# A change to a kernel

A Trainium2 kernel in raw Bass. Each change is traced through the code before it is run; then its result is given, and at the end why.

## The inputs

From the reference program:

~~~python
kernel_name = 'mk_decoder_preln_d1_seqx_r8_a13c59'
~~~

The reference program's inputs, by name, type and shape:

~~~text
x: float32 [4, 256, 256]
itok_BxS_13_99985: int32 [4, 256]
ctx_2048: float32 [4, 256, 256]
L0_attn_wq_codes: float32 [256, 2048]
L0_attn_wq_scales: float32 [8, 2048]
L0_attn_bq: float32 [2048]
L0_attn_wk_codes: float32 [256, 2048]
L0_attn_wk_scales: float32 [8, 2048]
L0_attn_bk: float32 [2048]
L0_attn_wv_codes: float32 [256, 2048]
L0_attn_wv_scales: float32 [8, 2048]
L0_attn_bv: float32 [2048]
L0_attn_wo_codes: float32 [2048, 256]
L0_attn_wo_scales: float32 [64, 256]
L0_attn_bo: float32 [256]
L0_ffn_router_w: float32 [32, 256]
L0_ffn_bias: float32 [32]
L0_ffn_w_gate: float32 [32, 256, 128]
L0_ffn_w_up: float32 [32, 256, 128]
L0_ffn_w_down: float32 [32, 128, 256]
L0_ffn_sw_gate: float32 [256, 128]
L0_ffn_sw_up: float32 [256, 128]
L0_ffn_sw_down: float32 [128, 256]
~~~

## The kernel

This version passes the check below. Parts that the changes do not touch are left out, as marked.

~~~python
from contextlib import ExitStack
import concourse.bass as bass
from concourse import mybir
F32 = mybir.dt.float32
F32R = mybir.dt.float32r
F16 = mybir.dt.float16
BF16 = mybir.dt.bfloat16
U32 = mybir.dt.uint32
I32 = mybir.dt.int32
ALU = mybir.AluOpType
ACT = mybir.ActivationFunctionType
AX = mybir.AxisListType
P = 128
T = 1024
D = 256
NT = T // P
KT = D // P
B, S = 4, 256
H, HD = 16, 128
FEAT = H * HD
QB = 32
G = H // 2
PAIRS = 2 * B
SCALE = float(HD) ** -0.5
EPS = 1e-5
NROUTE = 4
VOCAB = 12500
HALF = 512
NH = T // HALF
NE, TOPK, FI = 32, 4, 128
SLOTS = 128
TILES = (T * TOPK + NE * (SLOTS - 1)) // SLOTS + 1
STEPS = 8
TRIPS = TILES // STEPS
LAST = 2
PACK = 4
assert TRIPS * STEPS == TILES == 64 and STEPS == 2 * PACK
CH = TOPK * NT
EW = 3 * D
Q, K, V, W = 0, 1, 2, 3
H0, VC, H1, WC = 0, 1, 2, 3
def wait(eng, sem, value):
    if isinstance(value, int) and value <= 0:
        return
    eng.wait_ge(sem, value)
def apart(eng):
    eng.nop(nofuse=True)
# ... lines 48 to 56 left out
    def tile(t):
        if first and t[0] == "w":
            return ("ctx", None, 0, t[3])
        return None if last and t[0] == "next" else t
    return [[tile(t) for t in slot] for slot in s]
PREP_SLOTS = {1: H0, 5: VC, 6: H1, 7: WC}
TURN, ATTEND = 2, 3
DRAIN = ATTEND
PRO_TILES = [("next", Q, 0, 0), ("next", K, 0, 0), ("next", Q, 0, 1), ("next", K, 0, 1)]
# ... lines 66 to 83 left out
    def of_slot(self, i, place):
        if i < 0:
            return [] if self.first else [(("prev", K, 0, 1), None, 1, False)]
        return [(t, number, pos, s >= PAIRS) for s, t, number, pos, at in self.tiles if s == i and at == place]
    def pair(self, i):
        return self.g * PAIRS + i
    def qk_count(self, t):
        kind, m, hp, half = t
        at = {(Q, 0): 0, (K, 0): 1, (Q, 1): 2, (K, 1): 3}[(m, half)] + 1
        if kind == "next":
            return self.g * 8 + 8 + at
        if kind == "prev":
            return self.g * 8 + at
        return self.g * 8 + 4 + at
    def v_count(self, n):
        return self.g * 4 + n + 1
    def w_done_count(self, b, final):
        return (self.g * 4 if final else (self.g - 1) * 4) + b + 2
# ... lines 102 to 115 left out
    def w_tile_number(self, b):
        for s, t, number, pos, place in self.tiles:
            if t[0] == "w" and t[3] == b and s < PAIRS:
                return number
    def weights(self, chunk, ahead):
        if ahead == 0 and self.first and chunk != WC:
            return {H0: 1, H1: 2, VC: 3}[chunk]
        base = self.g * 4 + 3 if (ahead or chunk == WC) else (self.g - 1) * 4 + 3
        return base + {H0: 1, VC: 2, H1: 3, WC: 4}[chunk] - (3 if (self.last and chunk == WC and not ahead) else 0)
def over_groups(eng, body):
    body(Plan(0))
    with eng.Fori(1, G - 1) as g:
        body(Plan(g))
    body(Plan(G - 1))
def decoder_layer(nc, a, out):
    ctx = ExitStack()
    with ctx:
        def sb(name, shape, dt=F32):
            return ctx.enter_context(nc.sbuf_tensor(name, shape, dt))
        def sem(name):
            return ctx.enter_context(nc.semaphore(name))
        bank = [ctx.enter_context(nc.psum_tensor(f"bank{n}", [P, HALF], F32)) for n in range(8)]
        bS, bP, bO, bJ = bank[0:2], bank[2:4], bank[4:6], bank[6:8]
        Z_BANKS = bank[2:6]
        ENDS = [bank[0:2], bank[6:8]]
# ... lines 141 to 156 left out
        before = sb("before", [P, P], BF16)
        upto = sb("upto", [NE, NE], BF16)
        ones = sb("ones", [P, P], BF16)
# ... lines 160 to 188 left out
        xg_at = nc.sbuf_base
# ... lines 190 to 200 left out
        arena_end = nc.sbuf_base
        cursor = [arena_at]
        def later(name, shape, dt=F32):
            n = {F32: 4, I32: 4, U32: 4, F16: 2, BF16: 2}[dt]
            for m in shape[1:]:
                n *= m
            t = nc.alloc_sbuf_tensor_at(name, shape, dt, offset=cursor[0])
            cursor[0] += -(-n // 32) * 32
            assert cursor[0] <= arena_end
            return t
# ... lines 211 to 223 left out
        member = later("member", [P, NT, NE], BF16)
# ... lines 225 to 227 left out
        tiles_b = later("tiles_b", [NE, P], BF16)
        end_e = later("end_e", [NE, 1])
        past = later("past", [NE, TILES], BF16)
        expert = later("expert", [1, TILES])
        column_of = later("column_of", [1, TILES], I32)
        used = later("used", [1, 1], I32)
        base = later("base", [P, NE])
        place = later("place", [P, NE, NT])
        slot_f = later("slot_f", [P, TOPK, NT])
        slot_i = later("slot_i", [P, TOPK, NT], I32)
        part_i = later("part_i", [P, 2, CH], I32)
        part_h = later("part_h", [P, 2, CH], F16)
        one_hot_at = cursor[0]
        in_tile = later("in_tile", [P, TILES, CH], F16)
        in_slot = later("in_slot", [P, SLOTS, CH], F16)
        gain = later("gain", [P, TOPK, NT])
        gsum = later("gsum", [P, NT])
        source = later("source", [P, TILES], I32)
        src = later("src", [P, STEPS], I32)
        cursor_end = cursor[0]
        cursor[0] = many_at
        xT = later("xT", [P, 2, D])
        xg = later("xg", [P, STEPS, D])
        ysb = later("ysb", [P, STEPS, D])
        assert LAST == 2 and one_hot_at + STEPS * D * 4 <= cursor_end
        xg_last = [nc.alloc_sbuf_tensor_at(f"xg_last{n}", [P, STEPS, D], F32, offset=at)
                   for n, at in enumerate((xg_at, one_hot_at))]
        gact = x_in[:, :, :].rearrange("p (a t) d -> p a (t d)", a=4)
        gm = prob[:, :, :, :].rearrange("p a q k -> p a (q k)")
        gu_hi = pT_hi[:, :, :, :].rearrange("p a q k -> p a (q k)")
        gu_lo = pT_lo[:, :, :, :].rearrange("p a q k -> p a (q k)")
        zeros = sb("zeros", [1, P], BF16)
        d_x = [sem(f"d_x{half}") for half in range(2)]
        d_b, d_bo, d_ids, d_cw = sem("d_b"), sem("d_bo"), sem("d_ids"), sem("d_cw")
        d_w = [sem(f"d_w{c}") for c in range(4)]
        d_out = sem("d_out")
# ... lines 264 to 292 left out
        t_r, a_r, v_r = sem("t_r"), sem("a_r"), sem("v_r")
        t_gu, a_s, v_h = sem("t_gu"), sem("a_s"), sem("v_h")
        t_hT, a_hT, t_dn = sem("t_hT"), sem("a_hT"), sem("t_dn")
        v_sh, a_y = sem("v_sh"), sem("a_y")
        t_x, v_x = sem("t_x"), sem("v_x")
        d_g = [sem(f"d_g{u}") for u in range(STEPS)]
        d_y = [sem(f"d_y{u}") for u in range(STEPS)]
# ... lines 300 to 304 left out
        bX, bG, bH, bY = bank[0:2], bank[2:4], bank[4:6], bank[6:8]
        SH = NT
        h_dram = nc.dram_tensor("h_dram", (T, D), F32, kind="Internal").ap()
        y_dram = nc.dram_tensor("y_dram", (TILES * SLOTS, D), F32, kind="Internal").ap()
# ... lines 309 to 314 left out
            def spread(rows):
                return rows.unsqueeze(1).to_broadcast([rows.shape[0], QB, rows.shape[1]])
# ... lines 317 to 333 left out
                dst_c = st_c[c][:, :, :].rearrange("p (h n) e -> p h (n e)", h=2)
                dst_s = st_s[c][:, :, :].rearrange("p (h n) e -> p h (n e)", h=2)
                eng.dma_start(dst_c, wo_codes[:, bass.ds(g * 2, 2), :]).then_inc(d_w[c], 16)
                for hp in range(2):
                    eng.dma_start(dst_s[:, hp, :],
                                  spread(a["wo_scales"][bass.ds(g * 8 + hp * 4, 4), :])).then_inc(d_w[c], 16)
        DMAS = {H0: 6, VC: 3, H1: 6, WC: 3}
        HT = NT // 2
        LN_STEPS = 2 * HT + 1 + 5 + HT
        R_MEMBER, R_TILES, R_PAST, R_EXPERT, R_HOT, R_SOURCE = 1, 2, 3, 4, 5, 6
        BEHIND = 3
        RSTEPS = 2 * NROUTE * KT
        def routed(n):
            return n // (NROUTE * KT), n // KT % NROUTE, n % KT
        block = ctx.enter_context(nc.Block())
        @block.sync
        def _(sp):
            def load_x(eng, half):
                ts = slice(half * HT, (half + 1) * HT)
                eng.dma_start(x_in[:, ts, :], x_rows[:, ts, :]).then_inc(d_x[half], 16)
# ... lines 354 to 370 left out
            def reload(g, chunks):
                for c in chunks:
                    sp.wait_ge(p_wl, g * 4 + 3 + {H0: 1, VC: 2, H1: 3, WC: 4}[c])
                    load_chunk(sp, c, g + (1 if c == WC else 2))
# ... lines 375 to 382 left out
            EB = NE // 4
            for q in range(4):
# ... lines 385 to 389 left out
                for t in range(KT):
                    sp.dma_start(gu[:, :, t, 0:FI], gate[:, :, t, :]).then_inc(d_m, 16)
                    sp.dma_start(gu[:, :, t, FI:2 * FI], up[:, :, t, :]).then_inc(d_m, 16)
                sp.dma_start(moe_w[:, es, 2 * D:EW], down).then_inc(d_m, 16)
            for half in range(2):
                ts = slice(half * HT, (half + 1) * HT)
                sp.wait_ge(v_ln, (4 + half + 1) * LN_STEPS)
                sp.dma_start(h_dram.rearrange("(t p) d -> p t d", p=P)[:, ts, :], h_row[:, ts, :]).then_inc(d_h, 16)
            sp.wait_ge(d_spare, 16 * (TILES * SLOTS // T - TOPK))
            for u in range(STEPS):
                sp.sem_inc(d_y[u], 16)
            def store(it):
                for u in range(STEPS):
                    sp.wait_ge(a_y, it * STEPS + u + 1)
                    sp.dma_start(y_dram[bass.ds((it * STEPS + u) * SLOTS, SLOTS), :], ysb[:, u, :]).then_inc(d_y[u], 16)
            with sp.Fori(0, TRIPS) as it:
                store(it)
            for t in range(0, NT, 2):
                sp.wait_ge(v_cmb, (t + 2) * TOPK)
                sp.dma_start(out_rows[:, t:t + 2, :], x_acc[:, t:t + 2, :]).then_inc(d_out, 16)
            sp.wait_ge(d_out, 16 * (NT // 2))
        @block.gpsimd
        def _(pool):
            def prep(c, wm, load_count, free=None):
                wait(pool, d_w[c], load_count)
                pool.tensor_tensor(st_c[c][:, :, :], st_c[c][:, :, :], st_s[c][:, :, :], ALU.mult).then_inc(p_wm, 1)
                wait(pool, p_wm, wm)
                wait(pool, a_wh, wm)
                pool.tensor_tensor(w_lo[c][:, :, :], st_c[c][:, :, :], w_hi[c][:, :, :], ALU.subtract).then_inc(p_wl, 1)
            pool.memset(ident[:, :], 0.0).then_inc(p_const, 1)
            pool.memset(zeros[:, :], 0.0).then_inc(p_const, 1)
            pool.wait_ge(p_const, 2)
            pool.affine_select(out=ident[:, :], in_=ident[:, :], compare_op=ALU.not_equal, fill=1.0,
                               base=0, pattern=[[-1, P]], channel_multiplier=1).then_inc(p_const, 1)
            for n, nm in enumerate(("bq", "bk", "bv")):
                pool.dma_start(b_rows[n * H:(n + 1) * H, :], a[nm].rearrange("(h d) -> h d", d=HD)).then_inc(d_b, 16)
            for n, c in enumerate((H0, H1, VC)):
                prep(c, n + 1, 16 * DMAS[c])
            def add_bias():
                for half in range(2):
                    pool.wait_ge(d_x[half], 16)
                pool.wait_ge(d_bo, 16)
                pool.tensor_tensor(x_acc[:, :, :], x_in[:, :, :],
                                   bo_b[:, :].unsqueeze(1).to_broadcast([P, NT, D]), ALU.add).then_inc(v_w, 1)
            def masks():
                pool.wait_ge(d_ids, 16)
                per = VOCAB // NROUTE
                for e in range(NROUTE):
                    pool.tensor_scalar(mask[:, e, :], ids[:, :], float(per * e) if e else float(per), None,
                                       ALU.is_ge if e else ALU.is_lt).then_inc(p_mask, 1)
                pool.wait_ge(p_mask, NROUTE)
                for e in range(1, NROUTE - 1):
                    pool.tensor_tensor(mask[:, e, :], mask[:, e, :], mask[:, e + 1, :], ALU.subtract).then_inc(p_mask, 1)
            def constants():
                pool.iota(iota_t[:, :], pattern=[[1, TILES]], base=0, channel_multiplier=0,
                          allow_small_or_imprecise_dtypes=True).then_inc(p_const, 1)
                pool.iota(iota_f[:, :], pattern=[[SLOTS, NT]], base=0, channel_multiplier=0,
                          allow_small_or_imprecise_dtypes=True).then_inc(p_const, 1)
                pool.memset(ones[:, :], 1.0).then_inc(p_const, 1)
                for i in range(PACK):
                    pool.memset(powers[:, :, i:i + 1], float(NE ** i)).then_inc(p_const, 1)
                pool.wait_ge(p_const, 6 + PACK)
                pool.affine_select(out=before[:, :], in_=ones[:, :], compare_op=ALU.is_gt, fill=0.0,
                                   base=0, pattern=[[1, P]], channel_multiplier=-1).then_inc(p_const, 1)
                pool.affine_select(out=upto[:, :], in_=ones[0:NE, 0:NE], compare_op=ALU.is_ge, fill=0.0,
                                   base=0, pattern=[[1, NE]], channel_multiplier=-1).then_inc(p_const, 1)
            def body(pl):
                g = pl.g
                if pl.last:
                    masks()
                for c in ((WC,) if pl.last else (H0, VC, H1, WC)):
                    ahead = 0 if c == WC else 1
                    prep(c, pl.weights(c, ahead), (g + ahead) * (16 * DMAS[c]) + 16 * DMAS[c])
                    if pl.first and c == H0:
                        add_bias()
                    if pl.first and c == WC:
                        constants()
            over_groups(pool, body)
            pool.wait_ge(p_mask, 2 * NROUTE - 2)
            for n in range(RSTEPS):
                half, e, ft = routed(n)
                pool.wait_ge(a_z, n + 1)
                pool.tensor_tensor(gact[:, n % 4, :], gact[:, n % 4, :], mask[:, e, half * HALF:(half + 1) * HALF],
                                   ALU.mult).then_inc(p_gm, 1)
            pool.wait_ge(t_y, RSTEPS)
            pool.iota(iota_e[:, :, :], pattern=[[1, NE], [0, CH]], base=0, channel_multiplier=0,
                      allow_small_or_imprecise_dtypes=True).then_inc(p_many, 1)
            pool.iota(iota_s[:, :, :], pattern=[[1, SLOTS], [0, CH]], base=0, channel_multiplier=0,
                      allow_small_or_imprecise_dtypes=True).then_inc(p_many, 1)
            pool.iota(iota_tc[:, :, :], pattern=[[1, TILES], [0, CH]], base=0, channel_multiplier=0,
                      allow_small_or_imprecise_dtypes=True).then_inc(p_many, 1)
            pool.iota(tok_id[:, :, :].rearrange("p s (k t) -> p s k t", k=TOPK), pattern=[[0, TILES], [0, TOPK], [P, NT]],
                      base=0, channel_multiplier=1, allow_small_or_imprecise_dtypes=True).then_inc(p_many, 1)
            pool.wait_ge(d_h, 32)
            pool.wait_ge(v_r, R_SOURCE)
            def gathers(it, first):
                for u in range(STEPS):
                    index = source[:, u:u + 1]
                    if not first:
                        wait(pool, t_x, (it - 1) * STEPS + (u + PACK if u % PACK == 0 else u + 1))
                        if u % PACK == 0:
                            pool.tensor_copy(src[:, u:u + PACK], source[:, bass.ds(it * STEPS + u, PACK)]).then_inc(p_src, 1)
                            wait(pool, p_src, (it - 1) * (STEPS // PACK) + u // PACK + 1)
                        apart(pool)
                        index = src[:, u:u + 1]
                    pool.indirect_dma_start(out=xg[:, u, :], out_offset=None, in_=h_dram,
                                            in_offset=bass.IndirectOffsetOnAxis(ap=index, axis=0)).then_inc(d_g[u], 16)
            gathers(0, True)
            with pool.Fori(1, TRIPS - LAST) as it:
                gathers(it, False)
            pool.wait_ge(t_gu, SH)
            for n in range(LAST * STEPS):
                index = source[:, (TRIPS - LAST) * STEPS + n:(TRIPS - LAST) * STEPS + n + 1]
# ... lines 503 to 505 left out
            for u in range(STEPS):
                pool.wait_ge(d_y[u], (tiles + (STEPS - 1 - u)) // STEPS * 16 + 16)
            apart(pool)
            for t in range(NT):
# ... lines 510 to 516 left out
            def statistics():
                for t in tiles:
                    dve.bn_stats(bn[:, t, :], src[:, t, :]).then_inc(v_ln, 1)
            def variances():
                for i, t in enumerate(tiles):
                    dve.wait_ge(v_ln, base + i + 1)
                    dve.bn_aggr(mv[:, t, :], bn[:, t, :]).then_inc(v_ln, 1)
                dve.wait_ge(v_ln, base + 2 * HT)
                dve.tensor_scalar(var[:, hs], mv[:, hs, 1], EPS, None, ALU.add).then_inc(v_ln, 1)
# ... lines 526 to 538 left out
            def rows():
                for t in tiles:
                    dve.tensor_scalar(h_row[:, t, :], src[:, t, :], mv[:, t, 0:1], rstd[:, t:t + 1],
                                      ALU.subtract, ALU.mult).then_inc(v_ln, 1)
            return statistics, variances, reciprocals, rows
        def ln_scalar(act, n, half):
            act.wait_ge(v_ln, (2 * n + half) * LN_STEPS + 2 * HT + 1)
            hs = slice(half * HT, (half + 1) * HT)
            act.activation(sd[:, hs], var[:, hs], ACT.Sqrt).then_inc(a_sd, 1)
        def ln_tensor(pe, n, half, banks):
            for kt in range(KT):
                for i in range(HT):
                    t = half * HT + i
                    pe.wait_ge(v_ln, (2 * n + half + 1) * LN_STEPS - HT + i + 1)
                    mm = pe.transpose(banks[kt][:, i * P:i * P + P], h_row[:, t, kt * P:kt * P + P], ident[:, :])
                mm.then_inc(t_ln, 1)
        def ln_high(act, n, half, banks):
            for kt in range(KT):
                act.wait_ge(t_ln, 4 * n + 2 * half + kt + 1)
                act.copy(hT_hi[:, kt, half * HALF:(half + 1) * HALF], banks[kt][:, :]).then_inc(a_ln, 1)
        def ln_low(dve, n, half, banks):
            sl = slice(half * HALF, (half + 1) * HALF)
            for kt in range(KT):
                dve.wait_ge(a_ln, 4 * n + 2 * half + kt + 1)
                dve.tensor_tensor(hT_lo[:, kt, sl], banks[kt][:, :], hT_hi[:, kt, sl], ALU.subtract).then_inc(v_lnlo, 1)
        FIRST = [bank[2:4], bank[4:6]]
        @block.tensor
        def _(pe):
            def mm3(o, l_hi, l_lo, r_hi, r_lo, start, stop, share=False):
                pe.matmul(o, l_lo, r_hi, start=start, stop=False, skip_group_check=share)
                pe.matmul(o, l_hi, r_lo, start=False, stop=False, skip_group_check=share)
                return pe.matmul(o, l_hi, r_hi, start=False, stop=stop, skip_group_check=share)
# ... lines 571 to 619 left out
            def scores(pl, i):
                p = pl.pair(i)
                wait(pe, a_exp, p - 1 if not (pl.first and i < 2) else 0)
                hp, b = i // B, i % B
                if b in (0, 2):
                    wait(pe, v_qk, pl.g * 8 + 4 * hp + (2 if b == 0 else 4))
                for qt in range(2):
                    qs = slice(b * S + qt * P, b * S + qt * P + P)
                    ks = slice(b * S, b * S + S)
                    mm = mm3(bS[i % 2][:, qt * S:(qt + 1) * S], qk_hi[:, hp, Q, qs], qk_lo[:, hp, Q, qs],
                             qk_hi[:, hp, K, ks], qk_lo[:, hp, K, ks], True, True)
                mm.then_inc(t_sc, 1)
            def turn(pl, i):
                p = pl.pair(i)
                wait(pe, v_p, p + 1)
                wait(pe, v_pT, p - 1 if not (pl.first and 0 <= i < 2) else 0)
                for kt in range(2):
                    for qt in range(2):
                        mm = pe.transpose(bP[i % 2][:, kt * S + qt * P:kt * S + qt * P + P],
                                          prob[:, i % 4, qt, kt * P:kt * P + P], ident[:, :])
                mm.then_inc(t_pT, 1)
            def attend(pl, i):
                p = pl.pair(i)
                wait(pe, v_pT, p + 1)
                wait(pe, v_o, p - 1 if not (pl.first and 0 <= i < 2) else 0)
                hp, b = (i % PAIRS) // B, i % B
                if 0 <= i < B:
                    wait(pe, v_v, pl.v_count(b))
                for kt in range(2):
                    mm = mm3(bO[i % 2][:, 0:S], v_hi[:, 2 * b + kt, hp, :], v_lo[:, 2 * b + kt, hp, :],
                             pT_hi[:, i % 2, kt, :], pT_lo[:, i % 2, kt, :], kt == 0, kt == 1)
                mm.then_inc(t_o, 1)
            for pos, t in enumerate(PRO_TILES):
                if pos == 1:
# ... lines 654 to 656 left out
            def body(pl):
                for i in range(PAIRS + (DRAIN + 1 if pl.last else 0)):
                    if i < PAIRS:
                        scores(pl, i)
                    for tile in pl.of_slot(i, 0):
                        proj_tile(pl, *tile)
                    if not (pl.first and i < TURN) and i < PAIRS + TURN:
                        turn(pl, i - TURN)
                    if not (pl.first and i < ATTEND) and i < PAIRS + ATTEND:
                        attend(pl, i - ATTEND)
                    for tile in pl.of_slot(i, 1):
                        proj_tile(pl, *tile)
            over_groups(pe, body)
            def zero(half):
                for yb in ENDS[half]:
                    pe.matmul(yb[:, :], zeros[:, :], zeros[:, 0:1].to_broadcast([1, HALF]), start=True, stop=True)
            def pre(n):
                half, e, ft = routed(n)
                wait(pe, v_t, n - 3)
                for kt in range(KT):
                    mm = mm3(Z_BANKS[n % 4][:, :], cT_hi[:, e, kt, ft * P:ft * P + P], cT_lo[:, e, kt, ft * P:ft * P + P],
                             hT_hi[:, kt, half * HALF:(half + 1) * HALF], hT_lo[:, kt, half * HALF:(half + 1) * HALF],
                             kt == 0, kt == KT - 1)
                mm.then_inc(t_z, 1)
            def post(n):
                half, e, ft = routed(n)
                pe.wait_ge(v_g, n + 1)
                for j in range(4):
                    yb = ENDS[half][j // 2][:, (j % 2) * D:(j % 2) * D + D]
                    mm = mm3(yb, gu_hi[:, n % 2, j * P:(j + 1) * P], gu_lo[:, n % 2, j * P:(j + 1) * P],
                             cT_hi[:, e, ft, :], cT_lo[:, e, ft, :], False, e == NROUTE - 1 and ft == KT - 1, True)
                mm.then_inc(t_y, 1)
            pe.wait_ge(d_r, 32)
            pe.wait_ge(v_o, G * PAIRS)
            for kt in range(KT):
                mm = pe.transpose(bank[5][:, kt * NE:(kt + 1) * NE], rw_rows[:, kt * P:(kt + 1) * P], ident[0:NE, 0:NE])
            mm.then_inc(t_rw, 1)
            pe.wait_ge(v_c, NROUTE)
            ln_tensor(pe, 1, 0, ENDS[0])
# ... lines 696 to 708 left out
            def gate_up(n, e, xT_of):
                for kt in range(KT):
                    w = sgu[:, kt, :, :].rearrange("p a i -> p (a i)") if e is None else \
                        moe_w[:, :, :].rearrange("p e m -> p (e m)")[:, bass.ds(e + kt * 2 * FI, 2 * FI)]
                    mm = pe.matmul(bG[n % 2][:, 0:2 * FI], xT_of(kt), w, start=kt == 0, stop=kt == KT - 1)
                mm.then_inc(t_gu, 1)
            def hidden_turn(n):
                pe.transpose(bH[n % 2][:, 0:SLOTS], hid[:, n % 2, :], ident[:, :]).then_inc(t_hT, 1)
            def down(n, e):
                w = moe_w[:, :, :].rearrange("p e m -> p (e m)")[:, bass.ds(e + 2 * D, D)]
                pe.matmul(bY[n % 2][:, 0:D], hidT[:, n % 2, :], w, start=True, stop=True).then_inc(t_dn, 1)
            def shared_gate_up(n):
                wait(pe, v_h, n - 1)
                gate_up(n, None, lambda kt: hT_f[:, kt, n * P:(n + 1) * P])
            def shared_turn(n):
                pe.wait_ge(v_h, n + 1)
                wait(pe, a_hT, n - 1)
                hidden_turn(n)
            def shared_down(n):
                pe.wait_ge(a_hT, n + 1)
                wait(pe, v_sh, n - 1)
                pe.matmul(bY[n % 2][:, 0:D], hidT[:, n % 2, :], sdn[:, :], start=True, stop=True).then_inc(t_dn, 1)
            def logits(half):
                for t in range(half * HT, (half + 1) * HT):
                    for kt in range(KT):
                        mm = pe.matmul(bank[0][:, t * NE:(t + 1) * NE], hT_f[:, kt, t * P:(t + 1) * P], rwT[:, kt, :],
                                       start=kt == 0, stop=kt == KT - 1)
                return mm
# ... lines 737 to 744 left out
            shared_turn(0)
            shared_turn(1)
            shared_gate_up(2)
            pe.wait_ge(a_hf, 3)
            pe.wait_ge(v_hf, 1)
            logits(1).then_inc(t_r, 1)
            shared_gate_up(3)
            shared_down(0)
            shared_down(1)
            for n in range(2, SH - 2):
                shared_turn(n)
                shared_gate_up(n + 2)
                shared_down(n)
            shared_turn(SH - 2)
            pe.wait_ge(v_r, R_MEMBER)
            pe.wait_ge(p_const, 8 + PACK)
            rank = bank[0]
            pe.matmul(rank[:, 0:NT * NE], before[:, :], member[:, :, :].rearrange("p t e -> p (t e)"),
                      start=True, stop=False, skip_group_check=True)
            for t in range(NT - 1):
                pe.matmul(rank[:, (t + 1) * NE:NT * NE].rearrange("p (t e) -> p t e", e=NE), ones[:, :],
                          member[:, t:t + 1, :].to_broadcast([P, NT - 1 - t, NE]),
                          start=False, stop=t == NT - 2, skip_group_check=True)
            for t in range(NT):
                mm = pe.matmul(bank[1][0:NE, 0:1], member[:, t, :], ones[:, 0:1], start=t == 0, stop=t == NT - 1)
            mm.then_inc(t_r, 1)
            shared_turn(SH - 1)
            shared_down(SH - 2)
            pe.wait_ge(v_r, R_TILES)
            pe.matmul(bank[2][0:NE, 0:1], upto[:, :], tiles_b[:, 0:1], start=True, stop=True)
            pe.matmul(bank[3][:, 0:NE], tiles_b[:, :], before[0:NE, 0:NE], start=True, stop=True).then_inc(t_r, 1)
            shared_down(SH - 1)
            pe.wait_ge(v_r, R_PAST)
            pe.matmul(bank[1][0:1, 0:TILES], ones[0:NE, 0:1], past[:, :], start=True, stop=True)
            pe.matmul(bank[1][0:1, TILES:TILES + 1], ones[0:NE, 0:1], tiles_b[:, 0:1], start=True, stop=True).then_inc(t_r, 1)
            pe.wait_ge(v_r, R_HOT)
            for c in range(CH):
                mm = pe.matmul(bank[0][:, 0:TILES], in_slot[:, :, c], in_tile[:, :, c], start=c == 0, stop=c == CH - 1)
            mm.then_inc(t_r, 1)
            at = [pe.alloc_register(f"at{i}") for i in range(STEPS)]
            def load_experts(word, first):
                apart(pe)
                pe.reg_load(at[first:first + PACK], column_of[0:1, bass.ds(word * PACK, PACK)])
            def column(tile):
                return pe.snap(at[tile % STEPS], min_val=0, max_val=(NE - 1) * EW)
            def row_turn(j, u, it):
                if isinstance(it, int) and it >= TRIPS - LAST:
                    n = j - (TRIPS - LAST) * STEPS
                    pe.wait_ge(d_gl[n], 16)
                    rows = xg_last[n // STEPS][:, n % STEPS, :]
                else:
                    wait(pe, d_g[u], it * 16 + 16)
                    rows = xg[:, u, :]
                wait(pe, v_x, j - 1)
                for kt in range(KT):
                    mm = pe.transpose(bX[u % 2][:, kt * SLOTS:(kt + 1) * SLOTS], rows[:, kt * P:(kt + 1) * P], ident[:, :])
                mm.then_inc(t_x, 1)
            def trip(it, first, last):
                for u in range(STEPS + (2 if last else 0)):
                    j = it * STEPS + u
                    if u == 2:
                        load_experts(it * 2 + 1, PACK)
                    if u == PACK + 2 and not last:
                        load_experts(it * 2 + 2, 0)
                    if u < STEPS - 1:
                        row_turn(j + 1, u + 1, it)
                    elif u == STEPS - 1 and not last:
                        row_turn(j + 1, 0, it + 1)
                    if u < STEPS:
                        wait(pe, v_x, j + 1)
                        wait(pe, v_h, j - 1 + SH)
                        gate_up(u, column(u), lambda kt: xT[:, u % 2, kt * SLOTS:(kt + 1) * SLOTS])
                    if not (first and u < 1) and u < STEPS + 1:
                        wait(pe, v_h, j + SH)
                        wait(pe, a_hT, j - 2 + SH)
                        hidden_turn(u - 1 + STEPS)
                    if not (first and u < 2):
                        wait(pe, a_hT, j - 1 + SH)
                        wait(pe, a_y, 0 if first and u < 4 else j - 3)
                        down(u - 2 + STEPS, column(u - 2))
            pe.wait_ge(v_r, R_SOURCE)
            pe.wait_ge(v_sh, SH)
            pe.wait_ge(d_m, 16 * 20)
            load_experts(0, 0)
# ... lines 829 to 837 left out
            def weights_high(c, count):
                wait(act, p_wm, count)
                act.copy(w_hi[c][:, :, :], st_c[c][:, :, :]).then_inc(a_wh, 1)
# ... lines 841 to 913 left out
            def routed_high(n):
                act.wait_ge(v_t, n + 1)
                wait(act, t_y, n - 1)
                act.copy(gu_hi[:, n % 2, :], gm[:, n % 4, :]).then_inc(a_g, 1)
# ... lines 918 to 927 left out
            def rows_copy(half, kt):
                act.wait_ge(t_ln, 8 + 2 * half + kt + 1)
                act.copy(hT_f[:, kt, half * HALF:(half + 1) * HALF], ENDS[half][kt][:, :]).then_inc(a_hf, 1)
            def silu(n, count):
                wait(act, t_gu, count + 1)
                wait(act, v_h, count - 1)
                act.activation(sg[:, n % 2, :], bG[n % 2][:, 0:FI], ACT.Silu).then_inc(a_s, 1)
            def hidden_copy(n, count):
                wait(act, t_hT, count + 1)
                wait(act, t_dn, count - 1)
                act.copy(hidT[:, n % 2, :], bH[n % 2][:, 0:SLOTS]).then_inc(a_hT, 1)
# ... lines 939 to 954 left out
            def trip(it, first, last):
                for u in range(STEPS + (2 if last else 0)):
                    j = it * STEPS + u
                    if u < STEPS:
                        silu(u, j + SH)
                    if not (first and u < 1) and u < STEPS + 1:
                        hidden_copy(u - 1 + STEPS, j - 1 + SH)
                    if not (first and u < 2):
                        wait(act, t_dn, j - 1 + SH)
                        s = (u - 2) % STEPS
                        if not first:
                            wait(act, d_y[s], (it + 1 if u >= 2 else it) * 16)
                        act.copy(ysb[:, s, :], bY[u % 2][:, 0:D]).then_inc(a_y, 1)
# ... lines 968 to 972 left out
        def _(dve):
# ... lines 974 to 1015 left out
            def body(pl):
                for i in range(PAIRS + (DRAIN + 2 if pl.last else 0)):
                    if i < PAIRS:
# ... lines 1019 to 1023 left out
                        wait(dve, a_exp, p - 1 if not (pl.first and i < 2) else 0)
                        dve.tensor_scalar(nmax[:, i % 2, :], rmax[:, i % 2, :], -SCALE, None, ALU.mult).then_inc(v_max, 1)
                    for tile in pl.of_slot(i - 1, 1):
                        proj_low(pl, *tile)
# ... lines 1028 to 1063 left out
            dve.wait_ge(t_rw, 1)
            dve.tensor_copy(rwT[:, :, :].rearrange("p k e -> p (k e)"), bank[5][:, 0:KT * NE]).then_inc(v_rw, 1)
            def routed_low(n):
                dve.wait_ge(a_g, n + 1)
                dve.tensor_tensor(gu_lo[:, n % 2, :], gm[:, n % 4, :], gu_hi[:, n % 2, :], ALU.subtract).then_inc(v_g, 1)
            def add_routed(half):
                dve.wait_ge(t_y, (half + 1) * RSTEPS // 2)
                for j in range(2):
                    t = half * HT + 2 * j
                    dve.tensor_tensor(x_acc[:, t:t + 2, :], ENDS[half][j][:, :].rearrange("p (a b) -> p a b", a=2),
                                      x_acc[:, t:t + 2, :], ALU.add).then_inc(v_y, 1)
                dve.wait_ge(v_y, 2 * half + 2)
            statistics, variances, reciprocals, rows = ln_vector(dve, 2, 0, x_acc)
            between = {4: lambda: ln_low(dve, 1, 1, ENDS[1]), 12: lambda: add_routed(0), 13: statistics, 14: variances}
            for n in range(RSTEPS):
                if n >= 1:
                    routed_low(n - 1)
                dve.wait_ge(p_gm, n + 1)
                dve.tensor_tensor(gm[:, n % 4, :], Z_BANKS[n % 4][:, :], gact[:, n % 4, :], ALU.mult).then_inc(v_t, 1)
                if n in between:
                    between[n]()
# ... lines 1085 to 1089 left out
            for part in (statistics, variances, reciprocals, rows):
                part()
            def product(n, count):
                wait(dve, a_s, count + 1)
                wait(dve, t_hT, count - 1)
                dve.tensor_tensor(hid[:, n % 2, :], bG[n % 2][:, FI:2 * FI], sg[:, n % 2, :], ALU.mult).then_inc(v_h, 1)
            def add_shared(t):
                dve.wait_ge(t_dn, t + 1)
                dve.tensor_tensor(x_acc[:, t, :], bY[t % 2][:, 0:D], x_acc[:, t, :], ALU.add).then_inc(v_sh, 1)
# ... lines 1099 to 1103 left out
            done = [0]
            def own(ins):
                done[0] += 1
                ins.then_inc(v_own, 1)
                dve.wait_ge(v_own, done[0])
# ... lines 1109 to 1121 left out
            dve.wait_ge(p_many, 1)
            own(dve.tensor_tensor(hot[:, :, :, :].rearrange("p e k t -> p e (k t)"), iota_e[:, :, :],
                                  chosen[:, :, :].rearrange("p k t -> p (k t)").unsqueeze(1).to_broadcast([P, NE, CH]),
                                  ALU.is_equal))
            add_shared(1)
            own(dve.tensor_tensor(two[:, :, :, :], hot[:, :, 0:2, :], hot[:, :, 2:4, :], ALU.add))
            product(5, 5)
            dve.tensor_tensor(member[:, :, :].rearrange("p t e -> p e t"), two[:, :, 0, :], two[:, :, 1, :],
                              ALU.add).then_inc(v_r, 1)
            for t in (2, 3):
                add_shared(t)
                product(t + 4, t + 4)
            dve.wait_ge(p_const, 8 + PACK)
            dve.wait_ge(t_r, 2)
            own(dve.tensor_copy(count[:, :], bank[1][0:NE, 0:1]))
            own(dve.tensor_scalar(over[:, :], iota_f[:, :], count[:, 0:1], None, ALU.is_lt))
            own(dve.tensor_reduce(tiles_e[:, :], over[:, :], AX.X, ALU.add))
            dve.tensor_scalar(tiles_b[:, :], ones[0:NE, :], tiles_e[:, 0:1], None, ALU.mult).then_inc(v_r, 1)
            add_shared(4)
            add_shared(5)
            dve.wait_ge(t_r, 3)
            own(dve.tensor_copy(end_e[:, :], bank[2][0:NE, 0:1]))
            dve.tensor_scalar(past[:, :], iota_t[0:NE, :], end_e[:, 0:1], None, ALU.is_ge).then_inc(v_r, 1)
            own(dve.tensor_scalar(base[:, :], bank[3][:, 0:NE], float(SLOTS), None, ALU.mult))
            own(dve.tensor_tensor(place[:, :, :].rearrange("p e t -> p t e"), bank[0][:, 0:NT * NE].rearrange("p (t e) -> p t e", e=NE),
                                  base[:, :].unsqueeze(1).to_broadcast([P, NT, NE]), ALU.add))
            dve.wait_ge(t_r, 4)
            dve.tensor_copy(used[:, :], bank[1][0:1, TILES:TILES + 1])
            own(dve.tensor_scalar(expert[:, :], bank[1][0:1, 0:TILES], float(NE - 1), None, ALU.min))
            dve.tensor_scalar(column_of[:, :], expert[:, :], float(EW), None, ALU.mult).then_inc(v_r, 1)
            own(dve.tensor_tensor(work[:, :, :, :], hot[:, :, :, :],
                                  place[:, :, :].unsqueeze(2).to_broadcast([P, NE, TOPK, NT]), ALU.mult))
            own(dve.tensor_reduce(slot_f[:, :, :], work[:, :, :, :].rearrange("p e k t -> p k t e"), AX.X, ALU.add))
            own(dve.tensor_copy(slot_i[:, :, :], slot_f[:, :, :]))
            flat = slot_i[:, :, :].rearrange("p k t -> p (k t)")
            dve.tensor_scalar(part_i[:, 0, :], flat, 7, None, ALU.logical_shift_right)
            own(dve.tensor_scalar(part_i[:, 1, :], flat, SLOTS - 1, None, ALU.bitwise_and))
            own(dve.tensor_copy(part_h[:, :, :], part_i[:, :, :]))
            dve.wait_ge(p_many, 4)
            dve.tensor_tensor(in_slot[:, :, :], iota_s[:, :, :], part_h[:, 1, :].unsqueeze(1).to_broadcast([P, SLOTS, CH]),
                              ALU.is_equal)
            own(dve.tensor_tensor(in_tile[:, :, :], iota_tc[:, :, :], part_h[:, 0, :].unsqueeze(1).to_broadcast([P, TILES, CH]),
                                  ALU.is_equal))
            dve.tensor_tensor(in_tile[:, :, :], in_tile[:, :, :], tok_id[:, :, :], ALU.mult).then_inc(v_r, 1)
            dve.wait_ge(t_r, 5)
            dve.tensor_copy(source[:, :], bank[0][:, 0:TILES]).then_inc(v_r, 1)
            add_shared(6)
            add_shared(7)
            own(dve.tensor_tensor(work[:, :, :, :], hot[:, :, :, :],
                                  score[:, :, :].rearrange("p t e -> p e t").unsqueeze(2).to_broadcast([P, NE, TOPK, NT]),
                                  ALU.mult))
            own(dve.tensor_reduce(gain[:, :, :], work[:, :, :, :].rearrange("p e k t -> p k t e"), AX.X, ALU.add))
            own(dve.tensor_reduce(gsum[:, :], gain[:, :, :].rearrange("p k t -> p t k"), AX.X, ALU.add))
            own(dve.tensor_scalar(gsum[:, :], gsum[:, :], 1e-20, None, ALU.add))
            own(dve.reciprocal(gsum[:, :], gsum[:, :]))
            own(dve.tensor_tensor(gain[:, :, :], gain[:, :, :], gsum[:, :].unsqueeze(1).to_broadcast([P, TOPK, NT]), ALU.mult))
            def row_copy(j, u):
                wait(dve, t_x, j + 1)
                wait(dve, t_gu, j - 1 + SH)
                dve.tensor_copy(xT[:, u % 2, :], bX[u % 2][:, 0:D]).then_inc(v_x, 1)
            def trip(it, last):
                for u in range(STEPS):
                    j = it * STEPS + u
                    if u < STEPS - 1 or not last:
                        row_copy(j + 1, u + 1)
                    product(u, j + SH)
            row_copy(0, 0)
            with dve.Fori(0, TRIPS - 1) as it:
                trip(it, False)
            trip(TRIPS - 1, True)
            dve.wait_ge(v_sh, NT)
            for n in range(NT * TOPK):
                t, k = n // (2 * TOPK) * 2 + n % 2, n // 2 % TOPK
                dve.wait_ge(d_yg[t], TOPK * 16)
                wait(dve, v_cmb, n - 1 if k else 0)
                dve.scalar_tensor_tensor(out=x_acc[:, t, :], in0=yg[k // 2][:, k % 2, t, :], scalar=gain[:, k, t:t + 1],
                                         in1=x_acc[:, t, :], op0=ALU.mult, op1=ALU.add).then_inc(v_cmb, 1)
_INS = {"x": "x", "tok": "itok_BxS_13_99985", "ctx": "ctx_2048",
        **{n: f"L0_attn_{n}" for n in ("wq_codes", "wq_scales", "bq", "wk_codes", "wk_scales", "bk",
# ... lines 1201 to 1203 left out
def kernel(**inputs):
# ... lines 1205 to 1210 left out
    for short, name in _INS.items():
        arr = _np.ascontiguousarray(inputs[name])
        arrays[f"in_{short}"] = arr
        args[short] = nc.dram_tensor(f"in_{short}", arr.shape, _mybir.dt.from_np(arr.dtype), kind="ExternalInput").ap()
    out = nc.dram_tensor("out_0", (B, S, D), _mybir.dt.float32, kind="ExternalOutput").ap()
# ... lines 1216 to 1219 left out
~~~

## The check

Each version is built for the chip and then run in the instruction-level simulator with its race detector on. The run must end, and the outputs must be finite and agree with the reference within bounds. A version can fail by a data race, a semaphore race, a deadlock, NaN or inf, wrong values, a read of memory that it has not written, or a refusal by the build. The simulator fills memory that was never written with NaN and refuses most reads of bytes that still belong to an earlier tile.

## Change 1, to the kernel above

~~~diff
--- before.py
+++ after.py
@@ -32,7 +32,7 @@
 TILES = (T * TOPK + NE * (SLOTS - 1)) // SLOTS + 1
 STEPS = 8
 TRIPS = TILES // STEPS
-LAST = 2
+LAST = 3
 PACK = 4
 assert TRIPS * STEPS == TILES == 64 and STEPS == 2 * PACK
 CH = TOPK * NT
@@ -237,21 +237,20 @@
         slot_i = later("slot_i", [P, TOPK, NT], I32)
         part_i = later("part_i", [P, 2, CH], I32)
         part_h = later("part_h", [P, 2, CH], F16)
-        one_hot_at = cursor[0]
-        in_tile = later("in_tile", [P, TILES, CH], F16)
-        in_slot = later("in_slot", [P, SLOTS, CH], F16)
         gain = later("gain", [P, TOPK, NT])
         gsum = later("gsum", [P, NT])
         source = later("source", [P, TILES], I32)
         src = later("src", [P, STEPS], I32)
-        cursor_end = cursor[0]
+        one_hot_at = cursor[0]
+        in_tile = later("in_tile", [P, TILES, CH], F16)
+        in_slot = later("in_slot", [P, SLOTS, CH], F16)
         cursor[0] = many_at
         xT = later("xT", [P, 2, D])
         xg = later("xg", [P, STEPS, D])
         ysb = later("ysb", [P, STEPS, D])
-        assert LAST == 2 and one_hot_at + STEPS * D * 4 <= cursor_end
         xg_last = [nc.alloc_sbuf_tensor_at(f"xg_last{n}", [P, STEPS, D], F32, offset=at)
-                   for n, at in enumerate((xg_at, one_hot_at))]
+                   for n, at in enumerate((xg_at, one_hot_at, one_hot_at + STEPS * D * 4))]
+        assert LAST == len(xg_last) and one_hot_at + 2 * STEPS * D * 4 <= arena_end
         gact = x_in[:, :, :].rearrange("p (a t) d -> p a (t d)", a=4)
         gm = prob[:, :, :, :].rearrange("p a q k -> p a (q k)")
         gu_hi = pT_hi[:, :, :, :].rearrange("p a q k -> p a (q k)")
@@ -340,7 +339,7 @@
         DMAS = {H0: 6, VC: 3, H1: 6, WC: 3}
         HT = NT // 2
         LN_STEPS = 2 * HT + 1 + 5 + HT
-        R_MEMBER, R_TILES, R_PAST, R_EXPERT, R_HOT, R_SOURCE = 1, 2, 3, 4, 5, 6
+        R_MEMBER, R_TILES, R_PAST, R_HOT, R_EXPERT, R_SOURCE = 1, 2, 3, 4, 5, 6
         BEHIND = 3
         RSTEPS = 2 * NROUTE * KT
         def routed(n):
@@ -408,6 +407,8 @@
                 sp.wait_ge(v_cmb, (t + 2) * TOPK)
                 sp.dma_start(out_rows[:, t:t + 2, :], x_acc[:, t:t + 2, :]).then_inc(d_out, 16)
             sp.wait_ge(d_out, 16 * (NT // 2))
+            for u in range(STEPS):
+                sp.wait_ge(d_y[u], 16 * (TRIPS + 1))
         @block.gpsimd
         def _(pool):
             def prep(c, wm, load_count, free=None):
@@ -751,13 +752,15 @@
             shared_gate_up(3)
             shared_down(0)
             shared_down(1)
-            for n in range(2, SH - 2):
+            for n in range(2, SH - 3):
                 shared_turn(n)
                 shared_gate_up(n + 2)
                 shared_down(n)
-            shared_turn(SH - 2)
             pe.wait_ge(v_r, R_MEMBER)
             pe.wait_ge(p_const, 8 + PACK)
+            for t in range(NT):
+                mm = pe.matmul(bank[1][0:NE, 0:1], member[:, t, :], ones[:, 0:1], start=t == 0, stop=t == NT - 1)
+            mm.then_inc(t_r, 1)
             rank = bank[0]
             pe.matmul(rank[:, 0:NT * NE], before[:, :], member[:, :, :].rearrange("p t e -> p (t e)"),
                       start=True, stop=False, skip_group_check=True)
@@ -765,18 +768,19 @@
                 pe.matmul(rank[:, (t + 1) * NE:NT * NE].rearrange("p (t e) -> p t e", e=NE), ones[:, :],
                           member[:, t:t + 1, :].to_broadcast([P, NT - 1 - t, NE]),
                           start=False, stop=t == NT - 2, skip_group_check=True)
-            for t in range(NT):
-                mm = pe.matmul(bank[1][0:NE, 0:1], member[:, t, :], ones[:, 0:1], start=t == 0, stop=t == NT - 1)
-            mm.then_inc(t_r, 1)
+            shared_turn(SH - 3)
+            shared_gate_up(SH - 1)
+            shared_turn(SH - 2)
+            pe.wait_ge(v_r, R_TILES)
+            pe.matmul(bank[1][0:NE, 0:1], upto[:, :], tiles_b[:, 0:1], start=True, stop=True)
+            pe.matmul(bank[1][:, NE:2 * NE], tiles_b[:, :], before[0:NE, 0:NE], start=True, stop=True).then_inc(t_r, 1)
             shared_turn(SH - 1)
+            shared_down(SH - 3)
             shared_down(SH - 2)
-            pe.wait_ge(v_r, R_TILES)
-            pe.matmul(bank[2][0:NE, 0:1], upto[:, :], tiles_b[:, 0:1], start=True, stop=True)
-            pe.matmul(bank[3][:, 0:NE], tiles_b[:, :], before[0:NE, 0:NE], start=True, stop=True).then_inc(t_r, 1)
+            pe.wait_ge(v_r, R_PAST)
+            pe.matmul(bank[2][0:1, 0:TILES], ones[0:NE, 0:1], past[:, :], start=True, stop=True)
+            pe.matmul(bank[2][0:1, TILES:TILES + 1], ones[0:NE, 0:1], tiles_b[:, 0:1], start=True, stop=True).then_inc(t_r, 1)
             shared_down(SH - 1)
-            pe.wait_ge(v_r, R_PAST)
-            pe.matmul(bank[1][0:1, 0:TILES], ones[0:NE, 0:1], past[:, :], start=True, stop=True)
-            pe.matmul(bank[1][0:1, TILES:TILES + 1], ones[0:NE, 0:1], tiles_b[:, 0:1], start=True, stop=True).then_inc(t_r, 1)
             pe.wait_ge(v_r, R_HOT)
             for c in range(CH):
                 mm = pe.matmul(bank[0][:, 0:TILES], in_slot[:, :, c], in_tile[:, :, c], start=c == 0, stop=c == CH - 1)
@@ -1128,27 +1132,23 @@
             product(5, 5)
             dve.tensor_tensor(member[:, :, :].rearrange("p t e -> p e t"), two[:, :, 0, :], two[:, :, 1, :],
                               ALU.add).then_inc(v_r, 1)
-            for t in (2, 3):
-                add_shared(t)
-                product(t + 4, t + 4)
+            add_shared(2)
+            product(6, 6)
             dve.wait_ge(p_const, 8 + PACK)
             dve.wait_ge(t_r, 2)
             own(dve.tensor_copy(count[:, :], bank[1][0:NE, 0:1]))
             own(dve.tensor_scalar(over[:, :], iota_f[:, :], count[:, 0:1], None, ALU.is_lt))
             own(dve.tensor_reduce(tiles_e[:, :], over[:, :], AX.X, ALU.add))
             dve.tensor_scalar(tiles_b[:, :], ones[0:NE, :], tiles_e[:, 0:1], None, ALU.mult).then_inc(v_r, 1)
-            add_shared(4)
-            add_shared(5)
+            product(7, 7)
+            add_shared(3)
             dve.wait_ge(t_r, 3)
-            own(dve.tensor_copy(end_e[:, :], bank[2][0:NE, 0:1]))
+            own(dve.tensor_copy(end_e[:, :], bank[1][0:NE, 0:1]))
             dve.tensor_scalar(past[:, :], iota_t[0:NE, :], end_e[:, 0:1], None, ALU.is_ge).then_inc(v_r, 1)
-            own(dve.tensor_scalar(base[:, :], bank[3][:, 0:NE], float(SLOTS), None, ALU.mult))
+            own(dve.tensor_scalar(base[:, :], bank[1][:, NE:2 * NE], float(SLOTS), None, ALU.mult))
             own(dve.tensor_tensor(place[:, :, :].rearrange("p e t -> p t e"), bank[0][:, 0:NT * NE].rearrange("p (t e) -> p t e", e=NE),
                                   base[:, :].unsqueeze(1).to_broadcast([P, NT, NE]), ALU.add))
-            dve.wait_ge(t_r, 4)
-            dve.tensor_copy(used[:, :], bank[1][0:1, TILES:TILES + 1])
-            own(dve.tensor_scalar(expert[:, :], bank[1][0:1, 0:TILES], float(NE - 1), None, ALU.min))
-            dve.tensor_scalar(column_of[:, :], expert[:, :], float(EW), None, ALU.mult).then_inc(v_r, 1)
+            add_shared(4)
             own(dve.tensor_tensor(work[:, :, :, :], hot[:, :, :, :],
                                   place[:, :, :].unsqueeze(2).to_broadcast([P, NE, TOPK, NT]), ALU.mult))
             own(dve.tensor_reduce(slot_f[:, :, :], work[:, :, :, :].rearrange("p e k t -> p k t e"), AX.X, ALU.add))
@@ -1163,29 +1163,33 @@
             own(dve.tensor_tensor(in_tile[:, :, :], iota_tc[:, :, :], part_h[:, 0, :].unsqueeze(1).to_broadcast([P, TILES, CH]),
                                   ALU.is_equal))
             dve.tensor_tensor(in_tile[:, :, :], in_tile[:, :, :], tok_id[:, :, :], ALU.mult).then_inc(v_r, 1)
+            dve.wait_ge(t_r, 4)
+            dve.tensor_copy(used[:, :], bank[2][0:1, TILES:TILES + 1])
+            own(dve.tensor_scalar(expert[:, :], bank[2][0:1, 0:TILES], float(NE - 1), None, ALU.min))
+            dve.tensor_scalar(column_of[:, :], expert[:, :], float(EW), None, ALU.mult).then_inc(v_r, 1)
             dve.wait_ge(t_r, 5)
             dve.tensor_copy(source[:, :], bank[0][:, 0:TILES]).then_inc(v_r, 1)
-            add_shared(6)
-            add_shared(7)
+            for t in (5, 6, 7):
+                add_shared(t)
+            def row_copy(j, u):
+                wait(dve, t_x, j + 1)
+                wait(dve, t_gu, j - 1 + SH)
+                dve.tensor_copy(xT[:, u % 2, :], bX[u % 2][:, 0:D]).then_inc(v_x, 1)
             own(dve.tensor_tensor(work[:, :, :, :], hot[:, :, :, :],
                                   score[:, :, :].rearrange("p t e -> p e t").unsqueeze(2).to_broadcast([P, NE, TOPK, NT]),
                                   ALU.mult))
             own(dve.tensor_reduce(gain[:, :, :], work[:, :, :, :].rearrange("p e k t -> p k t e"), AX.X, ALU.add))
+            row_copy(0, 0)
             own(dve.tensor_reduce(gsum[:, :], gain[:, :, :].rearrange("p k t -> p t k"), AX.X, ALU.add))
             own(dve.tensor_scalar(gsum[:, :], gsum[:, :], 1e-20, None, ALU.add))
             own(dve.reciprocal(gsum[:, :], gsum[:, :]))
             own(dve.tensor_tensor(gain[:, :, :], gain[:, :, :], gsum[:, :].unsqueeze(1).to_broadcast([P, TOPK, NT]), ALU.mult))
-            def row_copy(j, u):
-                wait(dve, t_x, j + 1)
-                wait(dve, t_gu, j - 1 + SH)
-                dve.tensor_copy(xT[:, u % 2, :], bX[u % 2][:, 0:D]).then_inc(v_x, 1)
             def trip(it, last):
                 for u in range(STEPS):
                     j = it * STEPS + u
                     if u < STEPS - 1 or not last:
                         row_copy(j + 1, u + 1)
                     product(u, j + SH)
-            row_copy(0, 0)
             with dve.Fori(0, TRIPS - 1) as it:
                 trip(it, False)
             trip(TRIPS - 1, True)
~~~

### Trace

1. The diff, hunk by hunk.
 - `LAST` goes from 2 to 3.
 - `later` layout: `gain`, `gsum`, `source` and `src` move in front of `one_hot_at`. `in_tile` and `in_slot` become the tail, and a third `xg_last` sits at `one_hot_at + 8192`.
 - `R_HOT` becomes 4 and `R_EXPERT` 5.
 - Sync queue: closing waits on `d_y[u]`.
 - Tensor queue: shared loop to `SH - 3`; count matmul before rank; turns, gate_ups and downs reordered; `upto`/base products move to bank 1, expert products to bank 2.
 - Vector queue: `add_shared`, `product` and the `column_of` block move.
 - Vector tail: `add_shared` 5, 6 and 7 follow `source`; `row_copy(0, 0)` moves up into the gain work.

2. Layout. `in_tile` takes 64·32·2 = 4096 bytes and `in_slot` 128·32·2 = 8192, so 12288 from `one_hot_at`. Each `xg_last` takes 8·256·4 = 8192, so the two laid there end at 16384. Do the last 4096 bytes leave the arena? `assert ... one_hot_at + 2 * STEPS * D * 4 <= arena_end` tests this at build; `arena_at` and the buffers between it and `arena_end` are in left-out lines, so the total cannot be formed. Does the second or third buffer overwrite `source` or `gain`? Both now lie below `one_hot_at`, so no. `in_tile` and `in_slot` are last read by the matmuls that raise `t_r` to 5; the gathers wait `v_r` at `R_SOURCE`, which follows `dve.wait_ge(t_r, 5)`. Closed for the printed names.

3. Trips. `pool.Fori(1, TRIPS - LAST)` now runs trips 1 to 4, and the tail covers n = 0..23, tiles 40..63. `row_turn` picks `xg_last[n // STEPS]` from trip 5 on, indices 0, 1, 2. The tensor queue's trip driver and the creation of `d_gl` are left out, so no claim is made about them.

4. `d_y`. One `sem_inc` of 16 and eight stores of 16 give 144; the new wait asks 16·9 = 144. It is reachable exactly and closes.

5. `v_r` order on the vector queue: member 1, tiles_b 2, past 3, in_tile 4, column_of 5, source 6. The renumbered constants match. Expert registers load after `R_SOURCE`, so `column_of` is complete.

6. PSUM.
 - Bank 1 holds the count until `own(dve.tensor_copy(count...))`; the `upto` write waits `R_TILES`, which is later. The two bank 1 products are single start/stop groups in disjoint columns, so a cleared bit harms neither.
 - Bank 2 is also `bG[0]`, last used by n = 6; `product(6, 6)` precedes `past`, and the expert matmuls wait `R_PAST`. Free by then.
 - Bank 0 holds rank until `place`; the next write waits `R_HOT`. Rank is issued before the matmul that raises `t_r` to 3, and the Trainium skill states that matmuls complete in program order, so `place` reads finished sums.

7. Wait counts of the shared expert (SH = 8). `shared_gate_up(n)` needs `v_h` ≥ n−1; `shared_turn(n)` needs `v_h` ≥ n+1 and `a_hT` ≥ n−1; `shared_down(n)` needs `a_hT` ≥ n+1 and `v_sh` ≥ n−1. Question: does every wait still find its increment?
 The new tensor loop is n = 2, 3, 4. `shared_down(4)` needs `v_sh` ≥ 3, so `add_shared(0..2)`. On the vector queue `add_shared(2)` follows member and waits `t_dn` ≥ 3, given by `shared_down(2)`. `product(5, 5)` before it needs `a_s` ≥ 6, from gate_up 5 in trip n = 3, and `t_hT` ≥ 4, from turn 3. It passes.

8. Middle. `product(6, 6)` needs gate_up 6 and turn 4, both issued. The tensor queue passes `R_MEMBER` and raises `t_r` to 2; turn 5 needs `v_h` 6, gate_up 7 needs 6, turn 6 needs 7. The vector queue takes `t_r` = 2, raises `v_r` to 2, and `product(7, 7)` needs gate_up 7 and `t_hT` ≥ 6, from turn 5. `add_shared(3)` needs `t_dn` ≥ 4. The tensor queue raises `t_r` to 3. No cycle here.

9. End. Turn 7 needs `v_h` 8: given. `shared_down(5)` needs `v_sh` ≥ 4, after `add_shared(3)`: given. `shared_down(6)` needs `v_sh` ≥ 5: `add_shared(4)` stands after `place`, before any wait on `t_r` ≥ 4, and wants only `t_dn` ≥ 5. Given. `R_PAST` passes and `t_r` becomes 4.
 Then `shared_down(SH - 1)`: n = 7, so `wait(pe, v_sh, n - 1)` asks `v_sh` ≥ 6. Who supplies the sixth increment? Each `add_shared` adds one through `.then_inc(v_sh, 1)`. By then the queue has run tiles 0 to 4, five increments. The sixth is `add_shared(5)`, now in `for t in (5, 6, 7):` after `dve.tensor_copy(source...)`, hence after `dve.wait_ge(t_r, 5)`.
 The fifth `t_r` increment is the `in_slot`/`in_tile` matmul chain, issued after `shared_down(SH - 1)` in the same tensor program. So the tensor queue waits for `v_sh` 6 and the vector queue waits for `t_r` 5.

10. Could the count be off by one? In the passing version tiles 0 to 5 ran before `dve.wait_ge(t_r, 3)`, giving exactly 6 before the same down, and only 6 and 7 came after `source`; that agrees with the wait. `pe.wait_ge(v_sh, SH)` and `dve.wait_ge(v_sh, NT)` both set the total at 8, and tiles 1 to 7 are printed, so the left-out lines supply tile 0 only. Could `t_r` start one higher? The first post-logits wait is `t_r` 2 with the count matmul as its source, following `logits(1).then_inc(t_r, 1)`. An extra earlier increment would let the passing version read the count before its matmul, so the numbering 2, 3, 4, 5 stands. The tensor wait precedes the chain in program order, so an early instruction cannot slip past it.

11. `row_copy(0, 0)` earlier: it needs `t_x` ≥ 1 and `t_gu` ≥ 7, and `xT` overlays the iota table `iota_e`, which `hot` finished reading before `source`. It is never reached.

12. Weighing. The layout and the trip driver have unseen lines but no printed fault. The cycle in step 9 is independent of timing and data: `v_sh` stops at 5 and `t_r` at 4. The forecast is a hang in the routing section, before any gather is issued.

Verdict before the run: it deadlocks (chance of passing: 3 in 100).

### Result

The version deadlocked.

~~~text
DeadlockException: Deadlock detected!
simulate(): machine quiescent with 46 timeline(s) still parked — deadlock:
  core 0 I-2562: parked on SemWait { wait: SyncWait { sync_type: semaphore, id: 169, ant_name: Some("v_sh"), wait_mode: sem_ge_imm, wait_value: Some(6), wait_reg: None }, receive_overhead_ns: 29 }
  core 0 I-2579: parked on DeviceAcqu
~~~

## Trying a fix

Step 9 found this fault. The parked I-2562 waits for `v_sh` at 6, the count `shared_down(SH - 1)` needs; the second entry, I-2579, is cut. The repair must run `add_shared(5)` before `dve.wait_ge(t_r, 5)`; tiles 6 and 7 may stay behind it.

~~~diff
--- before.py
+++ after.py
@@ -1164,4 +1164,5 @@
                                   ALU.is_equal))
             dve.tensor_tensor(in_tile[:, :, :], in_tile[:, :, :], tok_id[:, :, :], ALU.mult).then_inc(v_r, 1)
+            add_shared(5)
             dve.wait_ge(t_r, 4)
             dve.tensor_copy(used[:, :], bank[2][0:1, TILES:TILES + 1])
@@ -1170,5 +1171,5 @@
             dve.wait_ge(t_r, 5)
             dve.tensor_copy(source[:, :], bank[0][:, 0:TILES]).then_inc(v_r, 1)
-            for t in (5, 6, 7):
+            for t in (6, 7):
                 add_shared(t)
             def row_copy(j, u):
~~~

`add_shared(5)` asks `t_dn` ≥ 6, which `shared_down(5)` gives once `v_sh` is 4, so no new cycle forms. It supplies the sixth `v_sh`, and the chain can raise `t_r` to 5. The total stays 8, before the early `row_copy(0, 0)`. The hang hid the expert loop: the third `xg_last`, the left-out trip driver, `d_gl`, and the bytes under `xT` remain risks. Printed counts agree, so passing is likely. Chance of passing: 85 in 100.

The patched version passed the check.

The patched version passed in the simulator; it was not run on a chip. The patch cures the fault and gives up only the late place of `add_shared(5)`, now ahead of `dve.wait_ge(t_r, 4)`. The cause says "The repair must run `add_shared(5)` before `dve.wait_ge(t_r, 5)`"; that is false. By the printed lines, moving `shared_down(SH - 1)` behind the `in_slot`/`in_tile` matmuls would break the cycle too; no run tested that.

## Why change 1 failed

The deciding rule is that a semaphore wait blocks its in-order queue, so two queues deadlock when each waits for an increment behind the other's wait. It comes from the code and the message. In the passing kernel, `add_shared(4)` and `add_shared(5)` before `dve.wait_ge(t_r, 3)` protected these lines. A chip would hang as well, since the Trainium skill's hang guide names unsatisfiable semaphore waits as a cause.

The trace in hindsight. The forecast was right, by the true cause. Step 9 decided it, and step 10 checked its count against the passing order. Step 11's claim that `xT` overlays the iota table `iota_e` rests on left-out lines. Step 2's arena fit and step 3's `d_gl` and trip driver were left open. The failing version was built and simulated, so the assert against `arena_end` held and the arena fit is settled by that result. The deadlock comes before any gather, so it does not settle the use of `d_gl` or the trip driver; the pass of the patched version, which keeps the layout and `LAST = 3`, settles them for the simulator.

To carry over. When consumer steps move past a wait on another queue, recount how many increments stand before that wait, and compare the total with every wait the other queue must pass before it signals back.
